# A change to a kernel

A Trainium2 kernel in raw Bass. Each change is traced through the code before it is run; then its result is given, and at the end why.

## The inputs

From the reference program:

~~~python
kernel_name = 'mk_recurrent_d1_jaxref_r4_0fa64e'
~~~

The reference program's inputs, by name, type and shape:

~~~text
L0_attn_x: float32 [8, 512, 256]
L0_attn_Wq: float32 [256, 256]
L0_attn_Wk: float32 [256, 256]
L0_attn_Wv: float32 [256, 256]
L0_attn_Wo: float32 [256, 256]
L0_attn_Wf: float32 [16, 256]
L0_attn_delta: float32 [16]
L0_attn_norm_weight: float32 [256]
L0_ffn_gate_w: float32 [8, 256]
L0_ffn_w_gate: float32 [8, 1024, 256]
L0_ffn_w_up: float32 [8, 1024, 256]
L0_ffn_w_down: float32 [8, 256, 1024]
~~~

## The kernel

This version passes the check below. Parts that the changes do not touch are left out, as marked.

~~~python
from contextlib import ExitStack
import numpy as np
import concourse.bass as bass
from concourse import mybir
ALU = mybir.AluOpType
ACT = mybir.ActivationFunctionType
AX = mybir.AxisListType
F32 = mybir.dt.float32
F32R = mybir.dt.float32r
I32 = mybir.dt.int32
U32 = mybir.dt.uint32
P = 128
B, N, D = 8, 512, 256
H, HD = 16, 16
E, I = 8, 1024
CAP = N // E * 2
TPB = N // P
NT = B * TPB
KD = D // P
NL = E + H
NLP = 32
TURNED, KEPT = 4, 2
HH = H // KD
# ... lines 24 to 28 left out
BW = 2 * KD * P + D
HI, LO = 0, 1
# ... lines 31 to 35 left out
def spread(ap, n):
    return ap.unsqueeze(len(ap.shape)).broadcast_to([*ap.shape, n])
def build(nc, x, w_attn, w_logit, delta, norm_w, w_experts, out):
# ... lines 39 to 46 left out
    with ExitStack() as whole:
        def sb_in(stack):
            return lambda name, shape, dt=F32: stack.enter_context(nc.sbuf_tensor(name, shape, dt))
        def ps_in(stack):
            return lambda name, shape: stack.enter_context(nc.psum_tensor(name, shape, F32))
# ... lines 52 to 60 left out
        sb = sb_in(whole)
        d_out = sems_in(whole)("d_out")
# ... lines 63 to 71 stand in the diff
        exp_tot = sb("exp_tot", [P, KD, NT])
        block_mask = sb("block_mask", [P, G4, 2, HD])
        one_col = sb("one_col", [P, 1])
        v_pad = sb("v_pad", [P, TPB, HH, 3, HD])
        arena = sb("arena", [P, NT * D], F32R)
        fixed = (q_stacks(arena), v_pad, block_mask, one_col)
        qs0, qs1, e_row = sb("qs0", [P, KD, N]), sb("qs1", [P, KD, N]), sb("e_row", [P, KD, N])
        xg, small, y_sb = sb("xg", [P, TPB, D]), sb("small", [P, TPB * D]), sb("y_sb", [P, TPB, D])
        logits = qs1[:, :, :].rearrange("p k n -> p (k n)")[:, 0:NT * NL].rearrange("p (t n) -> p t n", n=NL)
        turned = [xg[:, :, :].rearrange("p t d -> p (t d)"), small[:, :]] \
# ... lines 82 to 85 left out
        xt_stored = [sems_in(whole)(f"xt_stored{s}") for s in range(TURNED)]
# ... lines 87 to 97 left out
    stack = ExitStack()
    return (stack, *(m(stack) for m in makers))
# ... lines 100 to 106 stand in the diff
        xn = [sb(f"xn{s}", [P, TPB, D]) for s in range(SLOTS)]
        w_raw = sb("w_raw", [P, 4, KD, D])
# ... lines 109 to 119 left out
        t_ps = [ps(f"t_ps{s}", [P, KD, N]) for s in range(2)]
# ... lines 121 to 123 left out
        w_in, consts, setup = sem("w_in"), sem("consts"), sem("setup")
        w_hi, w_lo, wo_scaled = sem("w_hi"), sem("w_lo"), sem("wo_scaled")
# ... lines 126 to 128 left out
        t_done, t_read, kept_hi, kept_lo = pair("t_done"), pair("t_read"), sem("kept_hi"), sem("kept_lo")
# ... lines 130 to 132 left out
        def keep_turned(engine, b):
            engine.wait_ge(t_done[b % 2], b // 2 + 1)
            if b >= TURNED:
                engine.wait_ge(l_done[b % 2], (b - TURNED) // 2 + 1)
                if b - TURNED < KEPT:
                    engine.wait_ge(kept_lo, b - TURNED + 1)
                else:
                    engine.wait_ge(xt_stored[b % TURNED], 16)
        with nc.Block() as block:
# ... lines 142 to 158 left out
            def _(pool):
# ... lines 160 to 205 left out
                pool.memset(f32(q_st[0]), 0.0).then_inc(setup, 1)
                finish_root(1)
                pool.memset(f32(q_st[1]), 0.0).then_inc(setup, 1)
                finish_root(2)
                finish_root(3)
                for b in range(KEPT):
# ... lines 212 to 218 stand in the diff
                                       ALU.subtract).then_inc(w_lo, 1)
                pool.wait_ge(w_hi, 2)
                pool.tensor_tensor(wo_r[:, LO, :, :], w_raw[:, 3, :, :], f32(wo_r[:, HI, :, :]),
                                   ALU.subtract).then_inc(w_lo, 1)
            @block.scalar
            def _(act):
                act.dma_start(wl[:, :, :], w_logit).then_inc(w_in, 16)
# ... lines 226 to 232 left out
                def scaled(b):
                    s = b % SLOTS
                    act.wait_ge(nw, 10 * (b // 2 + 1))
                    if b >= SLOTS:
                        act.wait_ge(xn_stored[s], 16 * (b // SLOTS))
                        act.wait_ge(t_done[b % 2], (b - SLOTS) // 2 + 1)
                    for t in range(TPB // parts(b)):
                        tile = b * TPB + t
                        ins = act.activation(xn[s][:, t, :], x_all[:, tile, :], ACT.Identity,
                                             scale=rstd[:, tile:tile + 1], bias=shift[:, tile:tile + 1])
                    ins.then_inc(xn_done[b], 1)
                def keep(b):
                    keep_turned(act, b)
                    act.activation(turned[b % TURNED].rearrange("p (k n) -> p k n", k=KD), t_ps[b % 2][:, :, :],
                                   ACT.Copy).then_inc(t_read[b % 2], 1)
                    if b < KEPT:
                        act.activation(xt_at[b][:, HI, :, :], t_ps[b % 2][:, :, :], ACT.Copy).then_inc(kept_hi, 1)
                roots(0)
                scaled(0)
                roots(1)
                scaled(1)
                keep(0)
                scaled(2)
                roots(2)
# ... lines 257 to 274 stand in the diff
                    dve.wait_ge(x_in[b], 16)
                    for t in range(b * TPB, (b + 1) * TPB):
# ... lines 277 to 285 left out
                def scaled(b):
                    s = b % SLOTS
                    dve.wait_ge(nw, 10 * (b // 2 + 1))
                    if b >= SLOTS:
                        dve.wait_ge(xn_stored[s], 16 * (b // SLOTS))
                        dve.wait_ge(t_done[b % 2], (b - SLOTS) // 2 + 1)
                    for t in range(TPB // 2, TPB):
                        tile = b * TPB + t
                        ins = dve.tensor_scalar(xn[s][:, t, :], x_all[:, tile, :], mv[:, tile, 0:1],
                                                rstd[:, tile:tile + 1], ALU.subtract, ALU.mult)
                    ins.then_inc(xn_done[b], 1)
# ... lines 297 to 302 left out
                def by_token(b):
                    s = b % 2
                    dve.wait_ge(lt_done[s], b // 2 + 1)
                    dve.tensor_copy(logits[:, b * TPB:(b + 1) * TPB, :],
                                    lt_ps[s][:, 0:P].rearrange("p (t n) -> p t n", n=NLP)[:, :, 0:NL])\
                       .then_inc(lt_read[s], 1)
# ... lines 309 to 322 left out
                scaled(4)
                by_token(0)
                by_feature(1)
# ... lines 326 to 341 stand in the diff
                def turn(b):
                    s = b % 2
                    pe.wait_ge(xn_done[b], parts(b))
                    if b >= 2:
                        pe.wait_ge(t_read[s], b // 2)
                        if b - 2 < KEPT:
                            pe.wait_ge(kept_hi, b - 1)
                    for k in range(KD):
                        for t in range(TPB):
                            mm = pe.transpose(t_ps[s][:, k, t * P:(t + 1) * P], xn[b % SLOTS][:, t, k * P:(k + 1) * P],
# ... lines 352 to 389 left out
def mixed(nc, stage, x, out, xn_dram, xt_dram, qk_dram, lb_tiles, s_dram, ffn_dram, w_experts, d_out, ident, tri, ones,
          head_rows, delta_row, logits, qs0, qs1, e_row, xg, small, y_sb, xt_stored, aff_t, top_val, top_at, neg_lb, exp_rest, exp_tot,
          attn_w, wo_r, topk, arena, fixed):
    stack, sb, ps, sem, pair = stage
# ... lines 394 to 400 left out
    AHEAD = 8
    TS, XS = B * SB, E * STEPS
    LAST = AHEAD + XS + 1
    GATE, UP, DOWN = 0, KD * P, 2 * KD * P
# ... lines 405 to 418 stand in the diff
        table = AFTER_GATE if place == "gate" else AFTER_DOWN
        if u % SB not in table:
# ... lines 421 to 424 left out
    order = {job: n for n, job in enumerate(FIRST)}
# ... lines 426 to 429 left out
    CHAIN, A_STEPS = 9, 10
# ... lines 431 to 435 left out
    PART = (slice(0, 2 * TPB), slice(2 * TPB, NT))
    GROUPS = (slice(0, 1), slice(1, TPB))
    with stack:
        xt = x_pieces(arena)
        s_at = [piece(1024 * b, 1024) for b in range(B)]
        k_st = [sb(f"k_st{s}", [3 * PAIR, NPAIR, P], F32R) for s in range(2)]
# ... lines 442 to 448 stand in the diff
        dec_both = sb("dec_both", [P, 2, G4, P])
        dec = [dec_both[:, s, :, :] for s in range(2)]
        state, sq = (small[:, n * D:(n + 1) * D].rearrange("p (k n) -> p k n", k=KD) for n in range(2))
        s_sb = [small[:, n * D:(n + 1) * D] for n in range(2, 4)]
        ot = sb("ot", [P, 2, KD, P], F32R)
        peak = sb("peak", [P, NT])
# ... lines 455 to 458 left out
        r1 = sb("r1", [P, NT])
        r2 = sb("r2", [P, NT])
        w_raw = [sb(f"w_raw{s}", [P, BW]) for s in range(2)]
# ... lines 462 to 465 left out
        gate_all = sb("gate_all", [P, E, B])
        idx_all = sb("idx_all", [P, E, B], I32)
        batch_base = sb("batch_base", [P, B, E])
        f_at = [f32(w_r[:, b, :, :]).rearrange("p l n -> p (l n)")[:, 0:TPB * D] for b in range(B)]
        x_at = [t[:, :, :].rearrange("p a b -> p (a b)") for t in (qs[0], qs[1], lb_row[0], lb_row[1], k_f, xg)] \
# ... lines 471 to 486 stand in the diff
        a_ps = ps("a_ps", [P, G4, P])
        o_ps = ps("o_ps", [P, 512])
        m_ps = ps("m_ps", [P, 512])
        o_both = o_ps[:, 0:D].rearrange("p (k n) -> p k n", k=KD)
        aff_ps, lb_ps = up_ps[0], by_tile(up_ps[1][:, :])
# ... lines 492 to 494 left out
        def bank_of(job):
            n = order[job]
            if n < len(FIRST):
                return (m_ps, a_ps[:, :, :].rearrange("p h n -> p (h n)"), g_ps)[n % 3]
            if job in (("x", 0, 0), ("x", 0, 1)):
                return up_ps[job[2]]
            return m_ps
        def free_at(job):
            n = order[job]
# ... lines 504 to 510 stand in the diff
        xt_in, row_in, lb_in, masked = pair("xt_in"), sem("row_in"), pair("lb_in"), sem("masked")
        st_in, qk_out, qk_th, qk_hi, lo_done = pair("st_in"), pair("qk_out"), sem("qk_th"), sem("qk_hi"), sem("lo_done")
        e_done, a_done, a_read, av_done = sem("e_done"), sem("a_done"), sem("a_read"), sem("av_done")
        row_exp, qs_done, inter_done = sem("row_exp"), sem("qs_done"), sem("inter_done")
        s_step, s_done, o_sq, o_hi, o_lo = sem("s_step"), sem("s_done"), sem("o_sq"), sem("o_hi"), sem("o_lo")
        s_out = pair("s_out")
        zero_set, zeroed, base_set = sem("zero_set"), sem("zeroed"), sem("base_set")
        w_in, w_hi, w_lo = pair("w_in"), sem("w_hi"), sem("w_lo")
        gathered, x_hi, scattered, y_read = sem("gathered"), sem("x_hi"), sem("scattered"), sem("y_read")
        g_done, sg_done, t_done = sem("g_done"), sem("sg_done"), sem("t_done")
        up_done, h_done, hh_done, hl_done, dn_done = (sem("up_done"), sem("h_done"), sem("hh_done"),
                                                      sem("hl_done"), sem("dn_done"))
# ... lines 523 to 528 stand in the diff
            return n if 0 <= m < MI and n < E * MI else None
        with nc.Block() as block:
            @block.sync
            def _(sp):
                def load_x(b):
                    sp.wait_ge(xt_stored[b % TURNED], 16 * ((b - KEPT) // TURNED + 1 if b % TURNED >= KEPT else 1))
                    sp.wait_ge(m_done, order["v", b - 2, 1] + 1)
# ... lines 536 to 552 left out
                def load_weights(n):
                    if n >= 2:
                        sp.wait_ge(w_lo, n - 1)
                    sp.dma_start(w_raw[n % 2][:, :], w_experts[n // MI, n % MI, :, :]).then_inc(w_in[n % 2], 16)
# ... lines 557 to 594 left out
                def store_out(b):
                    sp.wait_ge(o_done, b + 1)
                    sp.dma_start(out[b * N:(b + 1) * N, :].rearrange("(t p) d -> p t d", p=P),
                                 x_at[b].rearrange("p (t d) -> p t d", t=TPB)).then_inc(o_out, 16)
                def store_lb(p):
                    sp.wait_ge(lb_turned, 2 * p + 2)
# ... lines 601 to 609 stand in the diff
                for i in range(2, 4):
                    store_part(0, i)
                sp.wait_ge(d_out, 16)
                sp.wait_ge(chain, CHAIN)
# ... lines 614 to 618 left out
                for u in range(LAST):
# ... lines 620 to 629 stand in the diff
                        if b >= 1:
                            load_x(b + 1)
                        load_rows(b + 1)
                    if u == TS - SB + 2:
                        sp.wait_ge(m_done, order["v", B - 1, 1] + 1)
# ... lines 635 to 656 left out
                    if u == TS + 3:
                        fetch_s(B - 1)
                        sp.wait_ge(scattered, 16 * TPB * (2 * E - 1))
                    if TS + 3 <= u < TS + 3 + F_EARLY:
# ... lines 661 to 663 left out
                        load_lb((u + 4) // 2)
# ... lines 665 to 672 stand in the diff
                sp.wait_ge(o_out, 16 * B)
            @block.gpsimd
            def _(pool):
# ... lines 676 to 679 left out
                def low(n):
                    pool.wait_ge(w_hi, n + 1)
                    pool.tensor_tensor(w_r[:, n % MI, LO, :], w_raw[n % 2][:, :], f32(w_r[:, n % MI, HI, :]),
                                       ALU.subtract).then_inc(w_lo, 1)
                def x_low(b):
                    pool.wait_ge(xt_hi, b - 1)
# ... lines 686 to 692 stand in the diff
                        pool.wait_ge(m_done, order["x", e, 1] + 1)
                    elif e >= 1:
                        pool.wait_ge(m_done, order["x", e - 1, 3] + 1)
                    for t in range(TPB):
                        b = half * TPB + t
                        pool.indirect_dma_start(
                            out=xg[:, t, :], out_offset=None, in_=xn_dram[:, :],
                            in_offset=bass.IndirectOffsetOnAxis(ap=idx_all[:, e, b:b + 1], axis=0))\
                            .then_inc(gathered, 16)
                def scatter(n):
                    e, half = n // HALVES, n % HALVES
                    pool.wait_ge(y_read, 2 * n + 2)
                    if n == 0:
                        pool.wait_ge(zeroed, 16 * B)
                    for t in range(TPB):
                        b = half * TPB + t
# ... lines 709 to 718 stand in the diff
                def gates_rest(p):
                    pool.wait_ge(a_step, A_STEPS * p + 2)
                    pool.tensor_scalar(u_sum[p], en[p], 1.0, None, ALU.add).then_inc(chain, 1)
                    pool.wait_ge(chain, CHAIN * p + 2)
                    pool.tensor_scalar(c1[p], u_sum[p], -1.0, None, ALU.add).then_inc(chain, 1)
                    pool.wait_ge(chain, CHAIN * p + 3)
                    pool.tensor_tensor(c1[p], en[p], c1[p], ALU.subtract).then_inc(chain, 1)
                    pool.tensor_scalar(z[p], z[p], 0.0, None, ALU.min).then_inc(chain, 1)
                def gates_log(p):
                    pool.wait_ge(a_step, A_STEPS * p + 4)
                    pool.wait_ge(chain, CHAIN * p + 5)
                    pool.tensor_tensor(c1[p], c1[p], ru[p], ALU.mult).then_inc(chain, 1)
                    pool.tensor_tensor(z[p], z[p], ln_u[p], ALU.subtract).then_inc(chain, 1)
                    pool.wait_ge(chain, CHAIN * p + 7)
                    pool.tensor_tensor(lf[p], z[p], c1[p], ALU.subtract).then_inc(chain, 1)
                def gates_left(p):
                    pool.wait_ge(a_step, A_STEPS * p + 7)
                    pool.tensor_tensor(exp_rest[:, PART[p], :], tot[p], lb[:, PART[p], :], ALU.subtract)\
                        .then_inc(chain, 1)
                def low_part(i):
                    which, m = (k_f, i) if i < 2 else (qs[0], i - 2)
                    pool.wait_ge(qk_hi, i + 1)
                    pool.tensor_tensor(qk_r[i % 2][:, LO, :], which[:, m, :], f32(qk_r[i % 2][:, HI, :]),
                                       ALU.subtract).then_inc(lo_done, 1)
                gates_sum(0)
# ... lines 744 to 767 stand in the diff
                        gather(u // SB + 1, 0)
                    if u % SB == MI and u // SB < E:
                        gather(u // SB, 1)
                    if u % SB == 6 and 2 <= u // SB + 1 < B:
                        x_low(u // SB + 1)
# ... lines 773 to 779 stand in the diff
                    kind, b, m = job
                    n = order[job]
                    bank = bank_of(job)
                    if kind in ("k", "q"):
                        act.wait_ge(m_done, n + 1)
                        if 1 <= n < len(FIRST):
# ... lines 786 to 806 left out
                def split(job):
                    kind, b, m = job
                    if kind in ("k", "q"):
                        n = 4 * b + IQ[kind, m]
                        whole = k_f if kind == "k" else qs[b % 2]
                        act.wait_ge(m_read, order[job] + 1)
                        if n >= 2:
                            act.wait_ge(qk_out[n % 2], 16 * (n // 2))
                        act.activation(qk_r[n % 2][:, HI, :], whole[:, m, :], ACT.Copy).then_inc(qk_hi, 1)
# ... lines 816 to 840 left out
                def x_high(b):
                    act.wait_ge(xt_in[b % 2], 16 * (b // 2))
                    act.activation(xt[b % 2][:, HI, :, :], f32(xt[b % 2][:, LO, :, :]), ACT.Copy).then_inc(xt_hi, 1)
                def gates_exp(p):
                    at = A_STEPS * p
                    act.wait_ge(chain, CHAIN * p + 1)
                    act.activation(en[p], z[p], ACT.Abs).then_inc(a_step, 1)
# ... lines 848 to 854 stand in the diff
                def sums(p):
                    r = PART[p]
                    act.wait_ge(lb_summed, p + 1)
                    act.activation(lb[:, r, :], lb_ps[:, r, :], ACT.Copy).then_inc(a_step, 1)
                    act.wait_ge(tot_summed, 2 * p + 2)
                    act.activation(tot_t[:, r], head_ps[0:H, r], ACT.Copy).then_inc(a_step, 1)
                    act.activation(tot[p], tot_ps[:, r, :], ACT.Copy).then_inc(a_step, 1)
                    act.wait_ge(a_step, A_STEPS * p + 5)
                    act.activation(neg_lb[:, r, :], lb[:, r, :], ACT.Copy, scale=-1.0).then_inc(a_step, 1)
# ... lines 864 to 870 left out
                def gates_left(p):
                    act.wait_ge(chain, CHAIN * (p + 1))
                    act.activation(exp_rest[:, PART[p], :], exp_rest[:, PART[p], :], ACT.Exp).then_inc(a_step, 1)
                def x_high(b):
                    act.wait_ge(xt_in[b % 2], 16 * (b // 2))
                    act.activation(xt[b % 2][:, HI, :, :], f32(xt[b % 2][:, LO, :, :]), ACT.Copy).then_inc(xt_hi, 1)
                act.wait_ge(soft, 2)
                act.activation(aff, aff, ACT.Exp).then_inc(aff_exp, 1)
                gates_exp(0)
# ... lines 880 to 899 stand in the diff
                    if 0 <= n < XS:
# ... lines 901 to 904 left out
                    if first:
                        evacuate(first)
                    if u % NG == 0 and NG <= u <= TS:
                        o_halves(u // NG - 1)
# ... lines 909 to 914 stand in the diff
                    if first:
                        split(first)
# ... lines 917 to 935 left out
                    if 0 <= u - TS - 5 < F_EARLY:
                        f = u - TS - 5
                        act.wait_ge(f_in[f], 16)
                        if f >= 2:
                            act.wait_ge(o_done, f - 1)
# ... lines 941 to 948 stand in the diff
                    kind, b, m = job
                    n = order[job]
# ... lines 951 to 969 left out
                    elif kind == "x":
                        half, kk = m // 2, m % 2
                        dst = slice(half * 512, (half + 1) * 512)
                        dve.wait_ge(x_hi, 4 * b + m + 1)
                        dve.tensor_tensor(xgt[:, LO, kk, dst], bank[:, :], f32(xgt[:, HI, kk, dst]), ALU.subtract)\
                           .then_inc(m_read, 1)
# ... lines 976 to 986 stand in the diff
                    at = 3 * b + c
                    dve.wait_ge(m_done, n + 1)
                    dve.wait_ge(inter_done, at)
                    if b == 0 and c == 0:
                        dve.wait_ge(xt_stored[1], 16)
# ... lines 992 to 996 left out
                    for kk in range(KD):
                        ins = dve.scalar_tensor_tensor(
# ... lines 999 to 1003 left out
                def split(job):
                    kind, b, m = job
                    if kind in ("k", "q"):
                        n = 4 * b + IQ[kind, m]
                        whole = k_f if kind == "k" else qs[b % 2]
                        if b >= 1:
                            dve.wait_ge(qk_hi, n + 1)
                            dve.tensor_tensor(qk_r[n % 2][:, LO, :], whole[:, m, :], f32(qk_r[n % 2][:, HI, :]),
                                              ALU.subtract).then_inc(lo_done, 1)
                        if IQ[kind, m] == 3:
                            dve.wait_ge(row_exp, b + 1)
                            dve.wait_ge(lo_done, n + 1)
                            dve.scalar_tensor_tensor(out=qs[b % 2][:, :, :], in0=qs[b % 2][:, :, :], scalar=0.5, in1=e_row[:, :, :],
                                                     op0=ALU.mult, op1=ALU.mult).then_inc(qs_done, 1)
                def score(t):
# ... lines 1019 to 1021 left out
                    dve.scalar_tensor_tensor(out=dec[p], in0=a_ps[:, :, :], scalar=0.25, in1=dec[p],
                                             op0=ALU.mult, op1=ALU.mult).then_inc(a_read, 1)
                def gated(n):
                    e, half = n // HALVES, n % HALVES
# ... lines 1026 to 1032 stand in the diff
                        ins = dve.tensor_scalar(y_sb[:, t, :], y_ps[:, t, :], gate_all[:, e, b:b + 1], None, ALU.mult)
                        if t % 2 == 1:
                            ins.then_inc(y_read, 1)
                def combine(f):
                    if f == 0:
# ... lines 1038 to 1044 stand in the diff
                        dve.wait_ge(c_step, 2 * f + 1)
                    for t in range(TPB):
                        at = slice(t * D, (t + 1) * D)
                        tile = f * TPB + t
                        ins = dve.scalar_tensor_tensor(out=g[:, at], in0=g[:, at], scalar=scales[:, tile:tile + 1],
                                                       in1=s_at[f][:, at], op0=ALU.mult, op1=ALU.mult)
# ... lines 1051 to 1068 left out
                def search(first, rounds):
                    for n in range(3 * first, 3 * (first + rounds)):
                        top_step(dve, topk, n, aff_t, top_val, top_at)
                router = logits[:, :, 0:E]
                dve.tensor_reduce(peak[:, :], router, AX.X, ALU.max).then_inc(soft, 1)
                dve.wait_ge(soft, 1)
                dve.tensor_tensor(aff, router, spread(peak[:, :], E), ALU.subtract).then_inc(soft, 1)
                dve.wait_ge(aff_exp, 1)
                dve.tensor_reduce(peak[:, :], aff, AX.X, ALU.add).then_inc(soft, 1)
# ... lines 1078 to 1096 stand in the diff
                    if 0 <= n < XS:
                        dve.wait_ge(sg_done, n + 1)
                        dve.scalar_tensor_tensor(out=sg[:, :], in0=sg[:, :], scalar=1.0, in1=g_ps[:, :],
                                                 op0=ALU.add, op1=ALU.mult).then_inc(t_done, 1)
                    if first:
                        evacuate(first)
# ... lines 1103 to 1108 left out
                    if first:
                        split(first)
                    if 0 <= n < XS:
                        dve.wait_ge(hh_done, n + 1)
                        dve.tensor_tensor(hid_r[n % 2][:, LO, :], up_ps[n % 2][:, :], f32(hid_r[n % 2][:, HI, :]),
                                          ALU.subtract).then_inc(hl_done, 1)
# ... lines 1115 to 1126 stand in the diff
                        gated(n // MI - 1)
                    if second:
                        evacuate(second)
                        split(second)
                    if u == TS + 1:
                        dve.wait_ge(m_read, order["y", B - 1, TPB - 1] + 1)
# ... lines 1133 to 1140 left out
            def _(pe):
                def make(job):
# ... lines 1143 to 1166 left out
                    elif kind == "u":
                        for kk in range(KD):
                            mm = pe.matmul(m_ps[:, kk * P:(kk + 1) * P], kd[:, kk * P:(kk + 1) * P],
                                           v_pad[:, m, kk * G4:(kk + 1) * G4, 0:3:2, :], start=True, stop=True)
                    elif kind == "x":
# ... lines 1172 to 1176 left out
                        for t in range(TPB):
                            mm = pe.transpose(bank[:, t * P:(t + 1) * P], xg[:, t, kk * P:(kk + 1) * P], ident[:, :])
                    elif kind == "y":
                        pe.wait_ge(o_lo, b * TPB + m + 1)
                        for j, (xp, wp) in enumerate(PASSES):
                            for kk in range(KD):
                                pe.matmul(m_ps[:, 0:D], ot[:, xp, kk, :], wo_r[:, wp, kk, :], start=(j == 0 and kk == 0),
                                          stop=(j == len(PASSES) - 1 and kk == KD - 1))
                        for kk in range(KD):
                            mm = pe.matmul(m_ps[:, D:D + 1], sq[:, kk, :], one_col[:, :], start=(kk == 0),
# ... lines 1187 to 1194 stand in the diff
                    if g == 0:
                        pe.wait_ge(st_in[ch % 2], 16 * LOADS * (ch // 2 + 1))
                    if t >= 1:
                        pe.wait_ge(a_read, t)
                    for j in range(G4 // 2):
                        r = g * G4 // 2 + j
                        mm = pe.matmul(a_ps[:, 2 * j:2 * j + 2, :], k_st[ch % 2][:, r, :], q_st[ch % 2][:, r, :, :],
                                       start=(j == 0), stop=True, skip_group_check=True)
                    mm.then_inc(a_done, 1)
                def values(t):
                    ch, g, p = t // NG, t % NG, t % 2
                    b, c, kk, late = ch // TPB, ch % TPB, g // 2, g % 2
# ... lines 1207 to 1257 left out
                def sums(p):
                    r = PART[p]
                    flat = lf[p].rearrange("p t h -> p (t h)")
                    pe.wait_ge(soft, 6)
                    if p:
                        pe.wait_ge(a_step, A_STEPS * p - 1)
                        pe.wait_ge(lb_turned, 2 * p)
                    pe.wait_ge(chain, CHAIN * p + 8)
                    pe.matmul(lb_ps[:, r, :].rearrange("p t h -> p (t h)"), tri[:, :], flat, start=True, stop=True,
                              skip_group_check=True).then_inc(lb_summed, 1)
                    pe.matmul(tot_ps[:, r, :].rearrange("p t h -> p (t h)"), ones[:, :], flat, start=True, stop=True,
                              skip_group_check=True).then_inc(tot_summed, 1)
                    for t in range(r.start, r.stop):
                        mm = pe.matmul(head_ps[0:H, t:t + 1], lf[p][:, t - r.start, :], ones[:, 0:1], start=True, stop=True,
                                       skip_group_check=True)
                    mm.then_inc(tot_summed, 1)
                def sums_turned(p):
                    r = PART[p]
                    pe.wait_ge(a_step, A_STEPS * p + 6)
                    for k in range(KD):
                        mm = pe.matmul(head_ps[:, (k + 1) * NT + r.start:(k + 1) * NT + r.stop], head_rows[:, k, :],
                                       tot_t[:, r], start=True, stop=True, skip_group_check=True)
                    mm.then_inc(head_tot, 1)
                    for g in range(GROUPS[p].start, GROUPS[p].stop):
                        mm = pe.transpose(lbt_ps[:, g, :], lb[:, g * 8:(g + 1) * 8, :].rearrange("p t h -> p (t h)"),
                                          ident[:, :])
                    mm.then_inc(lb_turned, 1)
# ... lines 1285 to 1299 stand in the diff
                    if 0 <= n < XS:
                        gate(n)
# ... lines 1302 to 1305 left out
                    if 1 <= u <= TS:
                        values(u - 1)
# ... lines 1308 to 1313 stand in the diff
                    if second:
                        make(second)
# ... lines 1316 to 1351 left out
~~~

## The check

Each version is built for the chip and then run in the instruction-level simulator with its race detector on. The run must end, and the outputs must be finite and agree with the reference within bounds. A version can fail by a data race, a semaphore race, a deadlock, NaN or inf, wrong values, a read of memory that it has not written, or a refusal by the build. The simulator fills memory that was never written with NaN and refuses most reads of bytes that still belong to an earlier tile. The race detector takes semaphore waits and drains, with what follows from them, as order. Queue order serves between TensorE's matmuls and transposes, except in the row-tile case below; on another engine it does not order a compute instruction's write after an earlier compute instruction's read, whatever the distance. It also counts as data races, when nothing orders them, two engines on one PSUM bank and 32-partition quadrant, reads included; two matmuls from different row tiles of one tiling mode into one bank and quadrant; and two Pool instructions in which different Q7 cores both read or both write the same 16 partitions, the cores being counted from each operand's start partition. A wait on an engine's compute instruction covers its earlier compute instructions. Most reads of SBUF or PSUM bytes last written under another tensor's name are refused, padding included.

## Change 1, to the kernel above

~~~diff
--- before.py
+++ after.py
@@ -63,9 +63,9 @@
         ident = sb("ident", [P, P])
         wo_r = sb("wo_r", [P, 2, KD, D], F32R)
         attn_w = sb("attn_w", [P, 2, 3, KD, D], F32R)
-        aff_t = sb("aff_t", [B * E, N])
-        top_val = sb("top_val", [B * E, CAP])
-        top_at = sb("top_at", [B * E, CAP], U32)
+        aff_t = sb("aff_t", [2 * B * E, N // 2])
+        top_val = sb("top_val", [2 * B * E, CAP])
+        top_at = sb("top_at", [2 * B * E, CAP], U32)
         topk = sems_in(whole)("topk")
         neg_lb = sb("neg_lb", [P, NT, H])
         exp_rest = sb("exp_rest", [P, NT, H])
@@ -100,7 +100,7 @@
 def normalise(nc, stage, x_tiles, xn_tiles, xt_dram, w_attn, w_logit, delta, norm_w, ident, tri, ones, head_rows,
               delta_row, logits, turned, xt_stored, y_sb, attn_w, wo_r, arena, fixed):
     stack, sb, ps, sem, pair = stage
-    SHARED = range(3, B)
+    SHARED = range(3, 6)
     SLOTS = 4
     with stack:
         x_all = sb("x_all", [P, NT, D])
@@ -212,7 +212,6 @@
                     pool.wait_ge(kept_hi, b + 1)
                     pool.tensor_tensor(xt_at[b][:, LO, :, :], turned[b].rearrange("p (k n) -> p k n", k=KD),
                                        f32(xt_at[b][:, HI, :, :]), ALU.subtract).then_inc(kept_lo, 1)
-                pool.memset(y_sb[:, :, :], 0.0).then_inc(setup, 1)
                 pool.wait_ge(w_hi, 1)
                 for n in (1, 0, 2):
                     pool.tensor_tensor(attn_w[:, LO, n, :, :], w_raw[:, n, :, :], f32(attn_w[:, HI, n, :, :]),
@@ -257,18 +256,14 @@
                 scaled(3)
                 keep(1)
                 roots(3)
+                act.wait_ge(w_in, 64)
+                act.activation(attn_w[:, HI, :, :, :], w_raw[:, 0:3, :, :], ACT.Copy).then_inc(w_hi, 1)
                 scaled(4)
                 keep(2)
                 scaled(5)
                 keep(3)
                 scaled(6)
                 scaled(7)
-                act.wait_ge(w_in, 64)
-                act.activation(attn_w[:, HI, :, :, :], w_raw[:, 0:3, :, :], ACT.Copy).then_inc(w_hi, 1)
-                for b in (5, 6, 7):
-                    keep(b)
-                act.wait_ge(wo_scaled, KD)
-                act.activation(wo_r[:, HI, :, :], w_raw[:, 3, :, :], ACT.Copy).then_inc(w_hi, 1)
             @block.vector
             def _(dve):
                 def measure(b):
@@ -326,16 +321,17 @@
                 scaled(5)
                 by_token(1)
                 by_feature(2)
-                scaled(6)
+                dve.wait_ge(wo_scaled, KD)
+                dve.tensor_copy(wo_r[:, HI, :, :], w_raw[:, 3, :, :]).then_inc(w_hi, 1)
                 by_token(2)
                 by_feature(3)
-                scaled(7)
-                keep_turned(dve, 4)
-                dve.tensor_copy(turned[0].rearrange("p (k n) -> p k n", k=KD), t_ps[0][:, :, :]).then_inc(t_read[0], 1)
-                by_token(3)
                 for b in range(4, B):
+                    keep_turned(dve, b)
+                    dve.tensor_copy(turned[b % TURNED].rearrange("p (k n) -> p k n", k=KD), t_ps[b % 2][:, :, :])\
+                       .then_inc(t_read[b % 2], 1)
+                    by_token(b - 1)
                     by_feature(b)
-                    by_token(b)
+                by_token(B - 1)
             @block.tensor
             def _(pe):
                 pe.wait_ge(consts, 8)
@@ -405,14 +401,14 @@
     ROUNDS = CAP // TOPK_ROUND
     MASKED = -1e30
     F_EARLY = TPB
-    BESIDE_JOB, BESIDE_STEP = (1, 1, 1, 5, 0), {0: 2, 1: 2, 2: 2, 3: 2}
+    BESIDE_JOB = (1, 1, 1, 13, 0)
     FIRST = [("k", 0, 0), ("k", 0, 1), ("q", 0, 0), ("q", 0, 1), ("v", 0, 0)]
     AFTER_GATE = {0: ("kt", 0, 0), 1: ("v", 0, 1), 2: ("u", 0, 0), 3: ("x", 0, 0), 4: ("kt", 0, 1),
                   6: ("u", 0, 1), 7: ("x", 0, 1), 8: ("kt", 0, 2), 9: ("k", 1, 0), 10: ("u", 0, 2),
                   11: ("q", 1, 0), 12: ("q", 1, 1), 13: ("v", 1, 0), 14: ("x", 0, 3)}
     AFTER_DOWN = {1: ("y", -1, 3), 5: ("y", 0, 0), 9: ("y", 0, 1), 10: ("k", 1, 1), 11: ("x", 0, 2),
                   13: ("y", 0, 2)}
-    SPECIAL = {("gate", 3): None, ("down", 3): ("top", 0, 0), ("down", 6): ("x", 0, 0)}
+    SPECIAL = {("gate", 3): None, ("down", 0): ("top", 0, 0), ("gate", 5): ("x", 0, 0)}
     def job_of(place, u):
         if (place, u) in SPECIAL:
             return SPECIAL[place, u]
@@ -442,7 +438,8 @@
         qs = [qs0, qs1]
         qk_r = [sb(f"qk_r{s}", [P, 2, N], F32R) for s in range(2)]
         lb_row = [sb(f"lb_row{s}", [P, HH, P]) for s in range(2)]
-        top_idx = sb("top_idx", [B * E, CAP])
+        top_idx = sb("top_idx", [2 * B * E, CAP])
+        top_rev = sb("top_rev", [2 * B * E, CAP])
         k_f = sb("k_f", [P, KD, N])
         th = sb("th", [P, N])
         kd = sb("kd", [P, D])
@@ -471,16 +468,20 @@
             + [dec_both[:, :, :, :].rearrange("p a b c -> p (a b c)"),
                v_pad[:, :, :, :, :].rearrange("p a b c d -> p (a b c d)")[:, 0:TPB * D]]
         aff = qs1[:, :, :].rearrange("p k n -> p (k n)")[:, NT * NL:NT * (NL + E)].rearrange("p (t e) -> p t e", e=E)
-        aff_c = kd[:, :].rearrange("p (c b e) -> p c b e", c=TPB, b=B)
+        aff_c = kd[:, :].rearrange("p (c h b e) -> p h b c e", c=2, h=2, b=B)
+        late, best, apart, near, val_a, val_b, at_a, at_b = (qs1[:, 0, n * B * E:(n + 1) * B * E]
+                                                             .rearrange("p (b e) -> p b e", b=B) for n in range(8))
         spare = [[t[:, n * 4:n * 4 + 1, :].rearrange("p a b -> p (a b)") for t in lb_row for n in range(2)]
                  + [dec[n][:, 0, :] for n in range(2)],
-                 [t[:, n * 384:(n + 1) * 384] for t in w_raw for n in range(2)]
-                 + [y_sb[:, 2 * n:2 * n + 2, :].rearrange("p t d -> p (t d)")[:, 0:384] for n in range(2)]]
+                 [t[:, n:n + 384] for n in (0, 384) for t in (y_sb[:, :, :].rearrange("p t d -> p (t d)"),
+                                                              xg[:, :, :].rearrange("p t d -> p (t d)"))]]
+        spare[1] = [spare[1][n] for n in (0, 1, 2, 2, 3, 1)]
         z, en, u_sum, ln_u, c1, ru = ([by_tile(spare[p][n]) for p in range(2)] for n in range(6))
         lf, tot = c1, en
         lb = by_tile(sg[:, :])
         lbt = [spare[p][3].rearrange("p (g n) -> p g n", n=P) for p in range(2)]
         g_row = [e_row[:, :, :].rearrange("p k n -> p (k n)"), small[:, :]]
+        g_of = [g_row[0], g_row[1]] * 2 + [g_row[0], g_row[1], y_sb[:, :, :].rearrange("p t d -> p (t d)"), g_row[0]]
         g_ps = ps("g_ps", [P, 512])
         up_ps = [ps(f"up_ps{s}", [P, 512]) for s in range(2)]
         y_ps = ps("y_ps", [P, TPB, D])
@@ -504,7 +505,7 @@
             if n < len(FIRST):
                 return max(0, n - 2)
             return n if bank_of(job) is m_ps else 0
-        m_done, m_read = sem("m_done"), sem("m_read")
+        m_done, m_read, merge = sem("m_done"), sem("m_read"), sem("merge")
         soft, aff_exp, aff_turned = sem("soft"), sem("aff_exp"), sem("aff_turned")
         chain, a_step, lb_summed, tot_summed = sem("chain"), sem("a_step"), sem("lb_summed"), sem("tot_summed")
         head_tot, lb_turned, xt_hi, xt_lo = sem("head_tot"), sem("lb_turned"), sem("xt_hi"), sem("xt_lo")
@@ -523,6 +524,7 @@
         r_step, x_in, s_in = sem("r_step"), sem("x_in"), sem("s_in")
         f_in, g2_done, c_step, o_done, o_out = sem("f_in"), sem("g2_done"), sem("c_step"), sem("o_done"), sem("o_out")
         f_in = [sem(f"f_in{b}") for b in range(B)]
+        last_out = [sem(f"last_out{t}") for t in range(TPB)]
         def block_of(u):
             m = u % SB - 2
             n = u // SB * MI + m
@@ -601,9 +603,8 @@
                     sp.dma_start(lb_tiles.rearrange("(g t) h n -> (t h) g n", g=TPB)[:, GROUPS[p], :], lbt[p])\
                       .then_inc(d_out, 16)
                 zero_rows = ffn_dram.rearrange("(p n) d -> p (n d)", p=P)
-                for n in range(B):
-                    sp.dma_start(zero_rows[:, n * TPB * D:(n + 1) * TPB * D],
-                                 y_sb[:, :, :].rearrange("p t d -> p (t d)")).then_inc(zeroed, 16)
+                for n in range(2):
+                    load_weights(n)
                 for i in range(2):
                     store_part(0, i)
                 store_lb(0)
@@ -620,10 +621,12 @@
                     b, at = u // SB, u % SB
                     if u == 1:
                         store_lb(1)
-                        sp.wait_ge(d_out, 32)
-                        sp.wait_ge(chain, 2 * CHAIN)
-                        for n in range(2):
-                            load_weights(n)
+                    if u == AHEAD:
+                        sp.wait_ge(zero_set, 1)
+                    if AHEAD <= u < AHEAD + B // 2:
+                        for n in range(2 * (u - AHEAD), 2 * (u - AHEAD) + 2):
+                            sp.dma_start(zero_rows[:, n * TPB * D:(n + 1) * TPB * D],
+                                         y_sb[:, :, :].rearrange("p t d -> p (t d)")).then_inc(zeroed, 16)
                     if u >= 1 and block_of(u - 1) is not None and block_of(u - 1) + 2 < E * MI:
                         load_weights(block_of(u - 1) + 2)
                     if at == 2 and b + 1 < B:
@@ -665,8 +668,8 @@
                 for n in range(F_EARLY):
                     store_out(n)
                 sp.wait_ge(dn_done, XS)
-                sp.wait_ge(scattered, 16 * TPB * 2 * E)
                 for n in range(F_EARLY, B):
+                    sp.wait_ge(last_out[n - F_EARLY], 16)
                     fetch_f(n)
                 for n in range(F_EARLY, B):
                     store_out(n)
@@ -686,7 +689,7 @@
                     pool.tensor_tensor(xt[b % 2][:, LO, :, :], f32(xt[b % 2][:, LO, :, :]), f32(xt[b % 2][:, HI, :, :]),
                                        ALU.subtract).then_inc(xt_lo, 1)
                 def gather(e, half):
-                    pool.wait_ge(m_read, order["top", 0, 0] + 1)
+                    pool.wait_ge(topk, 3 * ROUNDS + 2)
                     if e == 0 and half == 0:
                         pool.wait_ge(xt_stored[0], 16)
                     if half == 1:
@@ -709,10 +712,11 @@
                         pool.indirect_dma_start(
                             out=ffn_dram[:, :],
                             out_offset=bass.IndirectOffsetOnAxis(ap=idx_all[:, e, b:b + 1], axis=0),
-                            in_=y_sb[:, t, :], in_offset=None, compute_op=ALU.add).then_inc(scattered, 16)
+                            in_=y_sb[:, t, :], in_offset=None, compute_op=ALU.add)\
+                            .then_inc(last_out[t] if n == 2 * E - 1 else scattered, 16)
                 def gates_sum(p):
                     if p == 1:
-                        pool.wait_ge(zeroed, 16 * B)
+                        pool.wait_ge(xt_stored[0], 16)
                     shape = [P, PART[p].stop - PART[p].start, H]
                     pool.tensor_tensor(z[p], logits[:, PART[p], E:NL], delta_row[:, :].unsqueeze(1).broadcast_to(shape),
                                        ALU.add).then_inc(chain, 1)
@@ -744,24 +748,27 @@
                 pool.iota(batch_base[:, :, :], pattern=[[N, B], [0, E]], base=0, channel_multiplier=0,
                           allow_small_or_imprecise_dtypes=True).then_inc(base_set, 1)
                 gates_rest(0)
-                gates_log(0)
                 low_part(0)
                 low_part(1)
-                gates_left(0)
+                gates_log(0)
                 low_part(2)
                 low_part(3)
+                gates_left(0)
                 gates_sum(1)
+                gates_rest(1)
                 mask(0)
-                gates_rest(1)
                 gates_log(1)
                 for u in range(LAST):
                     n = u - AHEAD
-                    if u == 3:
-                        gather(0, 0)
                     if u % 2 == 0 and u < TS - 2:
                         mask(u // 2 + 1)
                     if u == 0:
                         gates_left(1)
+                    if u == 1:
+                        gather(0, 0)
+                    if u == 4:
+                        pool.wait_ge(d_out, 32)
+                        pool.memset(y_sb[:, :, :], 0.0).then_inc(zero_set, 1)
                     if n % MI == 1 and n > 1:
                         scatter(n // MI - 1)
                     if u % SB == SB - 1 and u // SB + 1 < E:
@@ -773,7 +780,8 @@
                     if block_of(u) is not None:
                         low(block_of(u))
                 scatter(2 * E - 1)
-                pool.wait_ge(scattered, 16 * TPB * 2 * E)
+                for t in range(TPB):
+                    pool.wait_ge(last_out[t], 16)
             @block.scalar
             def _(act):
                 def evacuate(job):
@@ -848,7 +856,7 @@
                     act.wait_ge(a_step, at + 1)
                     act.activation(en[p], en[p], ACT.Exp, scale=-1.0).then_inc(a_step, 1)
                 def gates_ln(p):
-                    act.wait_ge(chain, CHAIN * p + 2)
+                    act.wait_ge(chain, CHAIN * p + 2 if p == 0 else CHAIN * p + 4)
                     act.activation(ln_u[p], u_sum[p], ACT.Ln).then_inc(a_step, 1)
                     act.wait_ge(a_step, A_STEPS * p + 3)
                     act.activation(ru[p], ln_u[p], ACT.Exp, scale=-1.0).then_inc(a_step, 1)
@@ -880,20 +888,19 @@
                 evacuate(FIRST[0])
                 split(FIRST[0])
                 evacuate(FIRST[1])
-                gates_ln(0)
                 split(FIRST[1])
                 evacuate(FIRST[2])
-                sums(0)
+                gates_ln(0)
                 split(FIRST[2])
                 evacuate(FIRST[3])
+                sums(0)
+                split(FIRST[3])
                 sums_turned(0)
-                split(FIRST[3])
+                evacuate(FIRST[4])
                 gates_left(0)
-                evacuate(FIRST[4])
                 gates_exp(1)
                 gates_ln(1)
                 decays(0)
-                sums(1)
                 for u in range(LAST):
                     n = u - AHEAD
                     first, second = job_of("gate", u), job_of("down", u)
@@ -909,6 +916,8 @@
                     if u + 1 < TS:
                         decays(u + 1)
                     if u == 0:
+                        sums(1)
+                    if u == 1:
                         sums_turned(1)
                         gates_left(1)
                         rows(0)
@@ -941,8 +950,14 @@
                         act.activation(g_row[f % 2], f_at[f], ACT.Tanh, scale=0.5).then_inc(g2_done, 1)
                 for f in range(F_EARLY, B):
                     act.wait_ge(f_in[f], 16)
-                    act.wait_ge(o_done, f - 1)
-                    act.activation(g_row[f % 2], f_at[f], ACT.Silu).then_inc(g2_done, 1)
+                    if f < F_EARLY + 2:
+                        act.wait_ge(o_done, f - 1)
+                    elif f == F_EARLY + 2:
+                        for t in range(TPB):
+                            act.wait_ge(last_out[t], 16)
+                    else:
+                        act.wait_ge(o_done, F_EARLY + 1)
+                    act.activation(g_of[f], f_at[f], ACT.Silu).then_inc(g2_done, 1)
             @block.vector
             def _(dve):
                 def evacuate(job):
@@ -976,11 +991,21 @@
                     elif kind == "top":
                         dve.wait_ge(m_done, n + 1)
                         dve.wait_ge(base_set, 1)
-                        dve.tensor_scalar(gate_all[:, :, :].rearrange("p e b -> p b e"),
-                                          m_ps[:, 0:B * E].rearrange("p (b e) -> p b e", b=B), 0.5, None, ALU.mult)
-                        dve.tensor_tensor(idx_all[:, :, :].rearrange("p e b -> p b e"),
-                                          m_ps[:, B * E:2 * B * E].rearrange("p (b e) -> p b e", b=B),
-                                          batch_base[:, :, :], ALU.add).then_inc(m_read, 1)
+                        dve.wait_ge(chain, CHAIN + 1)
+                        dve.tensor_copy(qs1[:, 0, 4 * B * E:8 * B * E], m_ps[:, 0:4 * B * E]).then_inc(m_read, 1)
+                        dve.wait_ge(m_read, n + 1)
+                        dve.tensor_tensor(late, val_b, val_a, ALU.is_gt).then_inc(merge, 1)
+                        dve.scalar_tensor_tensor(out=apart, in0=at_b, scalar=float(N // 2), in1=at_a,
+                                                 op0=ALU.add, op1=ALU.subtract).then_inc(merge, 1)
+                        dve.tensor_tensor(near, at_a, batch_base[:, :, :], ALU.add).then_inc(merge, 1)
+                        dve.tensor_tensor(best, val_a, val_b, ALU.max).then_inc(merge, 1)
+                        dve.wait_ge(merge, 2)
+                        dve.tensor_tensor(apart, late, apart, ALU.mult).then_inc(merge, 1)
+                        dve.wait_ge(merge, 4)
+                        dve.tensor_scalar(gate_all[:, :, :].rearrange("p e b -> p b e"), best, 0.5, None, ALU.mult)
+                        dve.wait_ge(merge, 5)
+                        dve.tensor_tensor(idx_all[:, :, :].rearrange("p e b -> p b e"), near, apart, ALU.add)\
+                           .then_inc(topk, 1)
                 def advance(b, c, n):
                     pairs = block_mask[:, :, :, :].rearrange("p j s d -> p (j s d)").unsqueeze(1).broadcast_to([P, KD, P])
                     new = m_ps[:, 0:D].rearrange("p (k n) -> p k n", k=KD)
@@ -1026,7 +1051,7 @@
                     dve.wait_ge(dn_done, (n + 1) * MI)
                     if n == 0:
                         dve.wait_ge(zeroed, 16 * B)
-                        dve.wait_ge(m_read, order["top", 0, 0] + 1)
+                        dve.wait_ge(topk, 3 * ROUNDS + 2)
                     dve.wait_ge(scattered, 16 * TPB * n)
                     for t in range(TPB):
                         b = half * TPB + t
@@ -1038,7 +1063,7 @@
                         dve.wait_ge(x_in, 16 * B)
                         dve.wait_ge(s_in, 16 * B)
                     dve.wait_ge(g2_done, f + 1)
-                    g, scales = g_row[f % 2], r2 if f < F_EARLY else r1
+                    g, scales = g_of[f], r2 if f < F_EARLY else r1
                     if f < F_EARLY:
                         dve.scalar_tensor_tensor(out=g, in0=g, scalar=1.0, in1=f_at[f],
                                                  op0=ALU.add, op1=ALU.mult).then_inc(c_step, 1)
@@ -1078,19 +1103,26 @@
                 dve.wait_ge(soft, 3)
                 dve.reciprocal(peak[:, :], peak[:, :]).then_inc(soft, 1)
                 dve.wait_ge(soft, 4)
-                dve.tensor_tensor(aff_c.rearrange("p c b e -> p b c e"), aff.rearrange("p (b c) e -> p b c e", c=TPB),
-                                  spread(peak[:, :].rearrange("p (b c) -> p b c", c=TPB), E), ALU.mult).then_inc(soft, 1)
+                for h in range(2):
+                    c = slice(2 * h, 2 * h + 2)
+                    ins = dve.tensor_tensor(aff_c[:, h, :, :, :], aff.rearrange("p (b c) e -> p b c e", c=TPB)[:, :, c, :],
+                                            spread(peak[:, :].rearrange("p (b c) -> p b c", c=TPB)[:, :, c], E), ALU.mult)
+                ins.then_inc(soft, 1)
                 evacuate(FIRST[0])
                 dve.wait_ge(aff_turned, 1)
-                dve.tensor_copy(aff_t[:, :], aff_ps[0:B * E, :]).then_inc(soft, 1)
+                dve.tensor_copy(aff_t[:, :], aff_ps[:, 0:N // 2]).then_inc(soft, 1)
                 dve.wait_ge(soft, 6)
                 done = 0
                 for job, rounds in zip(FIRST[1:], BESIDE_JOB):
                     search(done, rounds)
                     done += rounds
                     evacuate(job)
-                search(done, BESIDE_JOB[-1])
-                done += BESIDE_JOB[-1]
+                dve.wait_ge(topk, 3 * ROUNDS)
+                low, high = slice(0, B * E), slice(B * E, 2 * B * E)
+                dve.tensor_copy(top_idx[low, :], top_at[low, :])
+                dve.tensor_copy(top_rev[low, :], top_val[low, :])
+                dve.tensor_copy(top_idx[high, :], top_at[high, ::-1])
+                dve.tensor_copy(top_rev[high, :], top_val[high, ::-1]).then_inc(topk, 1)
                 for u in range(LAST):
                     n = u - AHEAD
                     first, second = job_of("gate", u), job_of("down", u)
@@ -1115,12 +1147,6 @@
                     if u % NG == 0 and NG <= u <= TS:
                         dve.wait_ge(o_hi, u // NG)
                         dve.tensor_tensor(ot[:, LO, :, :], o_both, f32(ot[:, HI, :, :]), ALU.subtract).then_inc(o_lo, 1)
-                    if u in BESIDE_STEP:
-                        search(done, BESIDE_STEP[u])
-                        done += BESIDE_STEP[u]
-                        if done == ROUNDS:
-                            dve.wait_ge(topk, 3 * ROUNDS)
-                            dve.tensor_copy(top_idx[:, :], top_at[:, :]).then_inc(topk, 1)
                     if u == 2:
                         split(FIRST[3])
                     if n >= MI and n % MI == 0:
@@ -1187,8 +1213,8 @@
                                            stop=(kk == KD - 1))
                     elif kind == "top":
                         pe.wait_ge(topk, 3 * ROUNDS + 1)
-                        pe.transpose(m_ps[:, 0:B * E], top_val[:, :], ident[0:B * E, 0:B * E])
-                        mm = pe.transpose(m_ps[:, B * E:2 * B * E], top_idx[:, :], ident[0:B * E, 0:B * E])
+                        pe.transpose(m_ps[:, 0:P], top_rev[:, :], ident[:, :])
+                        mm = pe.transpose(m_ps[:, P:2 * P], top_idx[:, :], ident[:, :])
                     mm.then_inc(m_done, 1)
                 def scores(t):
                     ch, g = t // NG, t % NG
@@ -1285,15 +1311,13 @@
                 for job in FIRST[:3]:
                     make(job)
                 pe.wait_ge(soft, 5)
-                for c in range(TPB):
-                    mm = pe.transpose(aff_ps[0:B * E, c * P:(c + 1) * P], aff_c[:, c, :, :].rearrange("p b e -> p (b e)"),
-                                      ident[:, :])
+                for c in range(2):
+                    mm = pe.transpose(aff_ps[:, c * P:(c + 1) * P], kd[:, c * P:(c + 1) * P], ident[:, :])
                 mm.then_inc(aff_turned, 1)
                 make(FIRST[3])
                 sums(0)
                 make(FIRST[4])
                 sums_turned(0)
-                sums(1)
                 for u in range(LAST):
                     n = u - AHEAD
                     first, second = job_of("gate", u), job_of("down", u)
@@ -1308,6 +1332,8 @@
                     if u < TS:
                         scores(u)
                     if u == 0:
+                        sums(1)
+                    if u == 1:
                         sums_turned(1)
                     if 1 <= n <= XS:
                         down(n - 1)
~~~

### Trace

**Step 1. Hunks in order.**
- Root buffers: `aff_t` becomes [128, 256]; `top_val` and `top_at` become [128, 128].
- `normalise`: `SHARED` becomes 3..5. Pool's `y_sb` memset on `setup` goes. ACT's `attn_w` copy (`w_hi`) moves earlier. The `wo_r` HI copy (`w_hi`) and keeps 5..7 (`t_read`, `turned`) go to DVE.
- Schedule: `BESIDE_JOB` is (1, 1, 1, 13, 0). "top" moves to down 0, ("x",0,0) to gate 5.
- Buffers: new `top_rev`; merge temporaries in `qs1[:, 0, :]`; `spare[1]` now lies in `y_sb` and `xg`; `g_of` is new.
- Semaphores: `merge` and `last_out` are new, and `topk` ends at 50.
- SP: weights 0 and 1 load at once; zero rows are stored at u = 8..11; the last fetches wait on `last_out`.
- Pool: gates reordered, `gather(0, 0)` at u = 1, `y_sb` memset at u = 4.
- ACT and PE: `sums(1)` at u = 0, `sums_turned(1)` at u = 1, `gates_ln(1)` waits chain 13.
- DVE: merge code, aff in two halves, four copies into `top_idx` and `top_rev`.

**Step 2. Two engines on `w_hi`.** Can DVE's increment satisfy Pool's `pool.wait_ge(w_hi, 1)` before the `attn_w` copy is done? DVE's copy follows `by_feature(2)`. Features of batch 2 need `turned[2]`, which ACT's `keep(2)` writes after the `attn_w` copy. The body of `by_feature` and PE's logits are left out. If the natural dependence holds, ACT's increment is ordered first, and no fault shows in the printed lines.

**Step 3. Keeps on DVE.** For b = 5, `keep_turned` waits `t_done[1]` at 3, meaning PE's turn(5), and turn(5) waited `t_read[1]` at 2, meaning keeps 1 and 3. The mixed incrementers are therefore ordered. turn(7) needs keep(5), which follows `by_feature(4)`; PE's order in 352–389 is left out. ACT's scaled(6) waits `t_done[0]` at 2, available early. Waits on `setup` are left out too.

**Step 4. Top-k arithmetic.** ROUNDS is 128 / 8 = 16, and 1+1+1+13 = 16, giving `topk` 48; the copies bring 49 and the merge 50. `aff_c` column c*128 + h*64 + b*8 + e holds tile 2h+c. After two transposes, row (h, b, e) holds tokens h*256..h*256+255. Both lists are descending, and the high one is reversed, so max(a_i, b_127-i) gives the top 128 of the union. The index is `near + late * (at_b + 256 - at_a)`, exact in fp32. The values are right.

**Step 5. Merge temporaries.** `qs1[:, 0, 256:512]` overlays logits. Their last Pool reader is `gates_sum(1)`, at chain 9 + 1 = 10, and `dve.wait_ge(chain, CHAIN + 1)` waits for that. The softmax reads are DVE's own and covered by the `soft` waits. `merge` 2, 4 and 5 order each temporary before its reader. m_ps columns 0..255 match the copy. No fault.

**Step 6. `spare[1]`, first uses.** The four pieces are y[0:384], xg[0:384], y[384:768], xg[384:768], taken as (0, 1, 2, 2, 3, 1). So z = y0, en = ru = tot = xg0, u_sum = ln_u = lbt = y384, c1 = lf = xg384.
- Chain values for p = 1: sum 10; rest 11, 12, 13, 14; log 15, 16, 17; left 18.
- Ln in place over u_sum: its last reader is chain 12, and ACT waits 13.
- ru over en: the last read of en is chain 13, also covered.
- tot over ru: ru's reader is chain 15; PE's sums waits 17 before `tot_summed`. Covered.
- `xg` was `turned[0]`, and `gates_sum(1)` waits `xt_stored[0]` at 16.

These uses are ordered among themselves.

**Step 7. `spare[1]`, release of `y_sb`.** Pool's memset waits `d_out` 32. That needs `store_lb(1)`, hence `lb_turned` 4, PE's `sums_turned(1)`, ACT's lb copy, PE's sums(1), and chain 17. All reads of z, u_sum and ln_u precede it, and lbt is read by the store itself. SP's zero stores follow `zero_set`, and `gated(0)` waits `zeroed` 128. This half is sound.

**Step 8. `spare[1]`, release of `xg`.** What orders the gather's write after the last read of tot[1]?
- The reader is Pool at u = 0: `pool.tensor_tensor(exp_rest[:, PART[p], :], tot[p], ...)`, which reads xg[0:384] and raises chain to 18.
- The writer is Pool at u = 1: `gather(0, 0)` issues indirect DMAs into `xg[:, t, :]`, t = 0 and 1 of which cover columns 0..511.
- Between them on Pool: `mask` runs on even u and stands before `gates_left(1)`; `block_of(0)` and `block_of(1)` are None; no scatter or x_low falls there.
- The gather's waits are `topk` 50 and `xt_stored[0]` 16. The second was already met before `gates_sum(1)`.

Does `topk` 50 imply chain 18? DVE's merge waits m_done, base_set, chain 10, `m_read` and its own `merge`. PE's "top" waits `topk` 49 and follows sums(1), which waits only chain 17. So PE's reads of lf[1] are covered, and ACT's write of tot[1] is covered by Pool's a_step 17 wait. The tensor_tensor's read is not.

The one printed compute-engine wait for chain 18 is ACT's `gates_left(1)` at u = 1, outside the path to "top". The old SP lines `sp.wait_ge(chain, 2 * CHAIN)` protected the former `w_raw` spare and were removed with it; nothing equivalent stands before the gather.

**Step 9. Could queue order close it?** The DMA is issued from Pool after the tensor_tensor, but on an engine other than TensorE the check does not order a write after an earlier read without a wait. The Trainium skill's GPSIMD engine reference says completion gates what waits on an instruction's semaphore and does not hold back the next Pool instruction. The pair of accesses therefore stays unordered. Unprinted waits in the "kt" evacuation might reach chain 18, but nothing printed says so.

**Step 10. The rest.** Early weight loads target buffers that no longer serve as spares. `last_out[t]` covers batch 4 + t; earlier adds are ordered through `gated`'s `scattered` waits, up to 16*4*15. g_of[6] = `y_sb` waits all four `last_out`. f = 7 reuses g_row[0] after `o_done` 5. `aff_t` shrinks 1 KiB while `top_rev` adds 512 B, so space is not a concern. Gate order: low_part(1) needs split(FIRST[1]), which precedes `gates_ln(0)`; chain 8 precedes sums(0). No cycle shows.

**Step 11. Weighing.** The leading finding is the gather's write into xg[0:384] against Pool's read of tot[1], with no wait between them; a detector that follows waits would report it whatever the timing. The unseen normalise order is a lesser risk. The forecast is a data race.

Verdict before the run: it fails with a data race (chance of passing: 27 in 100).

### Result

The version failed with a data race.

~~~text
RaceCondition: Single-core race (core 0)
WRITE(xg) without proper synchronization with prior op READ(xg) which is Pool instruction #91, but this WRITE is only synchronized with Pool instructions through #89. The current op is SDMA packets on SWDGE queue 0 (qPoolDynamic) engines 0,1,2,3,4,5,6,7,8,9,10,11,12,13,14,15 (#0 on engine 0).
Prior Instruction I-1583 :  PL TensorTensor wait:S[a_step]>=17 out=[dt.float32@exp_rest_set+128:[[512, 128], [1, 384]]] in=[dt.float32@xg_set:[[1024, 128], [1, 384]], dt.float32@sg_set+128:[[512, 128], [1, 384]]] op=AluOpType.subtract  update:S[chain]++1
Current Instruction I-1588 :  PL DMACopy out=[dt.float32@xg_set:[[1024, 128], [1, 256]]] in=[dt.float32@xn_dram_set:[[256, 4096], [1, 256]], dt.int32@idx_all_set:[[64, 128], [1, 1]], R[Pool_last_index_1586]] queue=qPoolDynamic mode=Copy oob_is_err=True cce_op=AluOpType.bypass single_packet=False ant_dge_precooked=False  update:S[gathered]+=16
~~~

## Trying a fix

Step 8 found this fault. Prior I-1583, Pool #91, is `gates_left(1)` reading `tot[1]` in xg columns 0..383 and raising `chain` to 18; the current I-1588 is `gather(0, 0)`, t = 0, writing columns 0..255, ordered only through Pool #89. A wait for 18 inside `gather` covers it.

~~~diff
--- before.py
+++ after.py
@@ -692,4 +692,5 @@
                     pool.wait_ge(topk, 3 * ROUNDS + 2)
                     if e == 0 and half == 0:
+                        pool.wait_ge(chain, 2 * CHAIN)
                         pool.wait_ge(xt_stored[0], 16)
                     if half == 1:
~~~

The read itself raises `chain` to 18, and Pool issues it at u = 0, before the gather at u = 1, so the wait orders both overlapping DMAs after it without a cycle. The count is the full two times nine. Space is unchanged. The remaining risk is a race that the first one hid, in the later zero stores, the merge temporaries in `qs1` or the `last_out` tail; their printed waits look complete, so a pass is more likely than not. Chance of passing: 76 in 100.

The patched version passed the check.

The run confirms that ordering the gather after the `chain` 18 read is enough for the check; the patched version was not run on a chip. The patch cures the fault and keeps all of the change. It gives up the first gather's freedom to start before that read ends. The `xt_stored[0]` wait beside it is redundant, since `gates_sum(1)` already makes it on Pool.

## Why change 1 failed

The deciding rule comes from the check: on an engine other than TensorE, queue order does not order a write after an earlier compute instruction's read. The new order needs a wait or a drain that covers the read, here through its own increment or that of a later Pool compute instruction, and the path to `topk` 50 reaches only `chain` 17.

In the starting kernel `spare[1]` lay in `w_raw` and `y_sb`, so these bytes of `xg` were not gate scratch.

The GPSIMD page of the Trainium skill says completion does not hold back the next Pool instruction. Whether a DMA would overtake the read was not run.

The trace in hindsight. Step 8 decided it, and it holds: it names the read and the write that the run reported. Step 9 rightly refused queue order as a closing.

Steps 2 and 3 rested on left-out normalise lines, and step 9 left open unprinted waits in the "kt" evacuation. The result settles the latter: they did not bring the order. The patched version keeps the `w_hi` and `t_read` sharing, so the check accepts those too.

To carry over. When scratch is moved into a buffer that a DMA or an engine instruction later writes, list the last reader of every aliased name and check that the waits or drains before that write cover the reader, for a compute reader by its own increment or that of a later compute instruction on its engine; with no drain, a count that stops short of a compute reader (here 17 instead of 18) leaves the read unordered, even on the issuing engine.
